# A change to a kernel

A Trainium2 kernel in Tile for eight cores. Each change is traced through the code before it is run; then its result is given, and at the end why.

## The inputs

From the reference program:

~~~python
kernel_name = 'mk_conv_seq_d1_conv_nhwc96_r2_b53883'
~~~

The reference program's inputs, by name, type and shape, before any split over the cores:

~~~text
x: bfloat16 [4, 128, 128, 48]
L0_conv_norm1_g: bfloat16 [48]
L0_conv_norm1_b: bfloat16 [48]
L0_conv_qkv_w: bfloat16 [48, 144]
L0_conv_qkv_b: bfloat16 [144]
L0_conv_proj_w: bfloat16 [48, 48]
L0_conv_proj_b: bfloat16 [48]
L0_conv_rel_bias_table: bfloat16 [225, 3]
L0_conv_norm2_g: bfloat16 [48]
L0_conv_norm2_b: bfloat16 [48]
L0_conv_fc1_w: bfloat16 [48, 192]
L0_conv_fc1_b: bfloat16 [192]
L0_conv_fc2_w: bfloat16 [192, 48]
L0_conv_fc2_b: bfloat16 [48]
~~~

## The kernel

This version passes the check below.

~~~python
import concourse.bass as bass
from concourse import mybir
from concourse.libnrt import PhysicalAddress, get_dma_mask_from_physical, logical_to_physical_core_id
from concourse.masks import make_identity
BF = mybir.dt.bfloat16
F32 = mybir.dt.float32
OP = mybir.AluOpType
ACTF = mybir.ActivationFunctionType
AX = mybir.AxisListType.X
ENG = mybir.EngineType
NCH = 4
PIX = 16
C = 48
def input_shard_spec():
    return {"x": (("core_a", "core_b"), "hbm", None, None)}
def _phys(arm, r):
    base = arm.logical - arm.logical % 8
    return logical_to_physical_core_id(base + r, arm.node_id_4, trn_type="TRN2")
def fl(ap):
    return ap.rearrange("p a b -> p (a b)")
class K:
    pass
def prep_loads(tc, k, ins):
    nc = tc.nc
    p = k.const
    k.wqkv_bf = p.tile([49, 144], BF, name="wqkv_bf")
    k.w1_bf = p.tile([49, 192], BF, name="w1_bf")
    k.gb = p.tile([49, 4], BF, name="gb")
    k.wpb = p.tile([128, 2, C], BF, name="wpb")
    k.b2 = p.tile([128, 2, C], BF, name="b2")
    k.w2a = p.tile([128, C], BF, name="w2a")
    k.w2b = p.tile([128, 2, C], BF, name="w2b")
    k.brev = p.tile([128, 8, 24], BF, name="brev")
    k.bias = p.tile([128, 3, 64], BF, name="bias")
    v = nc.vector
    v.memset(k.gb[:], 1.0)
    v.memset(k.wpb[:], 0.0)
    v.memset(k.b2[:], 0.0)
    v.memset(k.w2b[:], 0.0)
    q1, q2 = nc.scalar, nc.gpsimd
    row = lambda ap: ap.unsqueeze(0)
    col = lambda ap: ap.unsqueeze(1)
    q1.dma_start(out=k.wqkv_bf[0:48, :], in_=ins["L0_conv_qkv_w"][:, :])
    q1.dma_start(out=k.wqkv_bf[48:49, :], in_=row(ins["L0_conv_qkv_b"][:]))
    q2.dma_start(out=k.gb[0:48, 0:1], in_=col(ins["L0_conv_norm1_g"][:]))
    q2.dma_start(out=k.gb[0:48, 1:2], in_=col(ins["L0_conv_norm1_b"][:]))
    tab = ins["L0_conv_rel_bias_table"]
    for par in range(2):
        for mi in range(8):
            src = bass.AP(tab[:, :].tensor, tab[:, :].offset + mi * 3, [[45, 8], [45, 8], [1, 24]])
            (q1 if mi % 2 else nc.sync).dma_start(out=k.brev[par * 64 + mi * 8:par * 64 + mi * 8 + 8, :, :], in_=src)
    q2.dma_start(out=k.gb[0:48, 2:3], in_=col(ins["L0_conv_norm2_g"][:]))
    q2.dma_start(out=k.gb[0:48, 3:4], in_=col(ins["L0_conv_norm2_b"][:]))
    q2.dma_start(out=k.w1_bf[0:48, :], in_=ins["L0_conv_fc1_w"][:, :])
    q2.dma_start(out=k.w1_bf[48:49, :], in_=row(ins["L0_conv_fc1_b"][:]))
    for h in range(2):
        b = 64 * h
        q1.dma_start(out=k.wpb[b:b + 48, h, :], in_=ins["L0_conv_proj_w"][:, :])
        q1.dma_start(out=k.wpb[b + 48:b + 49, h, :], in_=row(ins["L0_conv_proj_b"][:]))
        q2.dma_start(out=k.b2[b + 48:b + 49, h, :], in_=row(ins["L0_conv_fc2_b"][:]))
        q2.dma_start(out=k.w2b[b:b + 64, h, :], in_=ins["L0_conv_fc2_w"][128:192, :])
    q2.dma_start(out=k.w2a[:, :], in_=ins["L0_conv_fc2_w"][0:128, :])
def prep_compute(tc, k):
    nc = tc.nc
    p, v, g, t = k.const, nc.vector, nc.gpsimd, nc.tensor
    k.idf = p.tile([64, 64], F32, name="idf")
    make_identity(nc, k.idf[:])
    k.idb = p.tile([128, 128], BF, name="idb")
    make_identity(nc, k.idb[:])
    k.jj = p.tile([128, 2, 64], BF, name="jj")
    g.memset(k.jj[:], 0.0)
    for par in range(2):
        a = k.jj[64 * par:64 * par + 64, :, :]
        g.affine_select(out=a, in_=a, compare_op=OP.not_equal, fill=1.0, base=-63,
                        pattern=[[0, 2], [1, 64]], channel_multiplier=1)
    k.mhalf = p.tile([128, PIX], F32, name="mhalf")
    v.memset(k.mhalf[:], -0.5)
    G = p.tile([49, 2, 2, 64], F32, name="G")
    v.memset(G[:], 0.0)
    for n in range(2):
        for h in range(2):
            v.tensor_scalar(out=G[:, n, h, 0:49], in0=k.idf[0:49, 0:49], scalar1=k.gb[:, 2 * n:2 * n + 1], scalar2=None, op0=OP.mult)
            v.tensor_copy(out=G[0:48, n, h, 48:49], in_=k.gb[0:48, 2 * n + 1:2 * n + 2])
    wqkv = p.tile([49, 144], F32, name="wqkv")
    v.tensor_copy(out=wqkv[:], in_=k.wqkv_bf[:])
    ps = k.psm.tile([128, 512], F32, name="pm")
    t.matmul(ps[:, 0:144], lhsT=fl(G[:, 0, :, :]), rhs=wqkv[:], start=True, stop=True)
    k.wvb = p.tile([128, 2, C], BF, name="wvb")
    v.memset(k.wvb[:], 0.0)
    for h in range(2):
        v.tensor_copy(out=k.wvb[64 * h:64 * h + 64, h, :], in_=ps[64 * h:64 * h + 64, 96:144])
    wqk = p.tile([64, 96], F32, name="wqk")
    v.tensor_copy(out=wqk[:], in_=ps[0:64, 0:96])
    ps2 = k.psm.tile([128, 512], F32, name="pm")
    for i in range(6):
        t.transpose(ps2[0:16, 64 * i:64 * i + 64], wqk[:, 16 * i:16 * i + 16], k.idf[:])
    wT = p.tile([16, 2, 3, 2, 64], F32, name="wT")
    for d in range(2):
        v.tensor_copy(out=wT[:, :, :, d, :], in_=ps2[0:16, 0:384].rearrange("p (a h c) -> p a h c", a=2, h=3))
    ps3 = k.psm.tile([128, 512], F32, name="pm")
    for h in range(3):
        t.matmul(ps3[:, 64 * h:64 * h + 64], lhsT=fl(wT[:, 0, h, :, :]), rhs=wT[:, 1, h, 0, :], start=True, stop=True)
    k.AB = p.tile([128, 3, 2, 64], BF, name="AB")
    v.memset(k.AB[:], 0.0)
    for h in range(2):
        v.tensor_scalar(out=k.AB[64 * h:64 * h + 64, :, h, :], in0=ps3[64 * h:64 * h + 64, 0:192].rearrange("p (h c) -> p h c", h=3),
                        scalar1=0.25, scalar2=None, op0=OP.mult)
    v.tensor_copy(out=k.bias[:].rearrange("p h (i j) -> p i j h", i=8), in_=k.brev[:].rearrange("p i (j h) -> p i j h", j=8))
    k.G = G
def prep_mlp(tc, k):
    nc = tc.nc
    p, v, t = k.const, nc.vector, nc.tensor
    w1 = p.tile([49, 192], F32, name="w1")
    v.tensor_copy(out=w1[:], in_=k.w1_bf[:])
    ps = k.psm.tile([128, 512], F32, name="pm")
    t.matmul(ps[:, 0:192], lhsT=fl(k.G[:, 1, :, :]), rhs=w1[:], start=True, stop=True)
    k.w1q = p.tile([128, 2, 128], BF, name="w1q")
    k.w1b = p.tile([128, 2, 64], BF, name="w1b")
    v.memset(k.w1q[:], 0.0)
    v.memset(k.w1b[:], 0.0)
    for h in range(2):
        s = slice(64 * h, 64 * h + 64)
        v.tensor_copy(out=k.w1q[s, h, :], in_=ps[s, 0:128])
        v.tensor_copy(out=k.w1b[s, h, :], in_=ps[s, 128:192])
    rs = p.tile([128, 2], F32, name="rs")
    v.tensor_reduce(out=rs[:], in_=k.wpb[:], op=OP.add, axis=AX)
    v.tensor_scalar(out=rs[:], in0=rs[:], scalar1=1.0 / C, scalar2=None, op0=OP.mult)
    k.wpc = p.tile([128, 2, C], BF, name="wpc")
    v.tensor_tensor(out=k.wpc[:], in0=k.wpb[:], in1=rs[:].unsqueeze(2).broadcast_to([128, 2, C]), op=OP.subtract)
    k.wpf = p.tile([128, 2, C], BF, name="wpf")
    v.tensor_tensor(out=k.wpf[:], in0=k.wpb[:], in1=k.b2[:], op=OP.add)
def ln1(tc, k, c, eng):
    nc = tc.nc
    v, g, w = nc.vector, nc.gpsimd, k.work
    px = slice(PIX * c, PIX * c + PIX)
    xs, xc = k.xs[:, px, :], k.xc[:, px, :]
    s1 = w.tile([128, PIX], F32, name="s1")
    v.tensor_reduce(out=s1[:], in_=xs, op=OP.add, axis=AX)
    v.tensor_scalar(out=s1[:], in0=s1[:], scalar1=1.0 / C, scalar2=None, op0=OP.mult)
    bc = lambda a: a[:].unsqueeze(2).broadcast_to([128, PIX, C])
    eng.tensor_tensor(out=xc, in0=xs, in1=bc(s1), op=OP.subtract)
    sq = w.tile([128, PIX, C], BF, name="sq")
    eng.tensor_tensor(out=sq[:], in0=xc, in1=xc, op=OP.mult)
    ss = w.tile([128, PIX], F32, name="ss")
    v.tensor_reduce(out=ss[:], in_=sq[:], op=OP.add, axis=AX)
    v.tensor_scalar(out=ss[:], in0=ss[:], scalar1=1.0 / C, scalar2=1e-5, op0=OP.mult, op1=OP.add)
    rstd = w.tile([128, PIX], F32, name="rstd")
    g.tensor_tensor(out=rstd[:], in0=ss[:], in1=k.mhalf[:], op=OP.pow)
    eng.tensor_tensor(out=k.xn[:, c].rearrange("p j a e -> p a j e")[:, :, :, 0:C], in0=xc.rearrange("p (a j) e -> p a j e", a=2),
                      in1=rstd[:].rearrange("p (a j) -> p a j", a=2).unsqueeze(3).broadcast_to([128, 2, 8, C]), op=OP.mult)
def attn(tc, k, c, ycopy):
    nc = tc.nc
    v, a, t, w = nc.vector, nc.scalar, nc.tensor, k.work
    pT = k.psm.tile([128, 8, 128], BF, name="pb")
    for j in range(8):
        t.transpose(pT[:, j, :], fl(k.xn[:, c, j]), k.idb[:])
    xT = w.tile([128, 8, 2, 8, 8], BF, name="xT")
    pTv = pT[:].rearrange("p j (s w i) -> p s w j i", s=2, w=8)
    for sd in range(2):
        v.tensor_copy(out=xT[:, :, sd], in_=pTv[:, sd])
    xTw = xT[:].rearrange("p w s j i -> p w (s j i)")
    y = w.tile([128, 3, 8, 2, 64], BF, name="y")
    n = 0
    for jh in range(2):
        for h in range(3):
            py = k.psm.tile([128, 512], F32, name="pm")
            t.matmul(py[:], lhsT=fl(k.AB[:, h, :, :]), rhs=xTw[:, 4 * jh:4 * jh + 4, :], start=True, stop=True)
            o = y[:, h, 4 * jh:4 * jh + 4].rearrange("p a b c -> p (a b c)")
            if ycopy[n]:
                a.copy(out=o, in_=py[:])
            else:
                v.tensor_copy(out=o, in_=py[:])
            n += 1
    vt = k.vt[c % 2]
    for hf in range(2):
        pv = k.psm.tile([128, 512], F32, name="pm")
        for w4 in range(4):
            t.matmul(pv[:, 96 * w4:96 * w4 + 96], lhsT=xTw[:, 4 * hf + w4, :], rhs=k.wvb[:], start=True, stop=True)
        v.tensor_copy(out=vt[:, 8 * hf:8 * hf + 8, :, 0:16], in_=pv[:, 0:384].rearrange("p (a h d) -> p a h d", a=8, h=3))
    PT = w.tile([128, 2, 8, 3, 64], BF, name="PT")
    for gr in range(4):
        S = k.pss.tile([128, 2, 512], F32, name="S")
        for par in range(2):
            r = slice(64 * par, 64 * par + 64)
            t.matmul(S[:, par, 0:384], lhsT=fl(k.jj[r, :, :]),
                     rhs=k.bias[r].rearrange("p h n -> p (h n)").unsqueeze(1).broadcast_to([64, 2, 192]), start=True, stop=False)
        for wi in range(2):
            for s in range(2):
                for par in range(2):
                    r = slice(64 * par, 64 * par + 64)
                    wr = 2 * gr + wi
                    t.matmul(S[64 * s:64 * s + 64, par, 192 * wi:192 * wi + 192], lhsT=xTw[r, wr, 64 * s:64 * s + 64],
                             rhs=y[r, :, wr, s, :].rearrange("p h (j i) -> p h i j", j=8),
                             start=False, stop=(wi == 1))
        a.activation(out=PT[:, :, 2 * gr:2 * gr + 2].rearrange("p a w h n -> p a (w h n)"), in_=S[:, :, 0:384], func=ACTF.Exp)
    o = k.ot[c % 2]
    for s in range(2):
        O = k.psm.tile([128, 512], F32, name="pm")
        r = slice(64 * s, 64 * s + 64)
        for w4 in range(4):
            for par in range(2):
                for h in range(3):
                    for wp in range(2):
                        wr = 2 * w4 + wp
                        b = (w4 * 2 + par) * 51 + h * 17
                        t.matmul(O[64 * wp:64 * wp + 64, b:b + 17], lhsT=PT[r, par, wr, h, :], rhs=vt[r, 2 * wr + par, h, :],
                                 start=True, stop=True)
        Ov = O[:, 0:408].rearrange("p (a h d) -> p a h d", a=8, h=3)
        rl = k.rl[:, c, s]
        v.reciprocal(out=rl, in_=Ov[:, :, :, 16])
        v.tensor_tensor(out=o[:, s].rearrange("p a b e -> p (a b) e")[:, :, 0:48].rearrange("p a (h d) -> p a h d", h=3),
                        in0=Ov[:, :, :, 0:16], in1=rl.unsqueeze(3).broadcast_to([128, 8, 3, 16]), op=OP.mult)
    pO = k.psm.tile([128, 8, 128], BF, name="pb")
    for s in range(2):
        for w4 in range(4):
            t.transpose(pO[:, 4 * s + w4, :], o[:, s, w4].rearrange("p a e -> p (a e)"), k.idb[:])
    OT = k.keep.tile([128, 8, 128], BF, name="OT")
    v.tensor_copy(out=OT[:], in_=pO[:])
    return fl(OT[:]).rearrange("p (t j) -> p j t", j=8)
def mlp(tc, k, c, OTv):
    nc = tc.nc
    v, a, t, w, g = nc.vector, nc.scalar, nc.tensor, k.work, nc.gpsimd
    xcv = k.xc[:].rearrange("p (w j) e -> p w j e", j=8)
    xsv = k.xs[:].rearrange("p (w j) e -> p w j e", j=8)
    rsv = k.res[:].rearrange("p (w j) e -> p w j e", j=8)
    x2n = k.x2n[c % 2]
    pT = k.psm.tile([128, 8, 128], BF, name="pb")
    x2T = w.tile([128, 8, 128], BF, name="x2T")
    G1 = w.tile([128, 2, 2, 512], BF, name="G1")
    G2 = w.tile([128, 2, 512], BF, name="G2")
    H2 = None
    for jh in range(2):
        js = slice(4 * jh, 4 * jh + 4)
        X = k.psm.tile([128, 2, 4, 64], F32, name="pm")
        Xf = X[:].rearrange("p a b e -> p (a b e)")[:, 0:384].rearrange("p (a b e) -> p a b e", a=2, b=4)
        t.matmul(Xf, lhsT=k.idb[:], rhs=xcv[:, 2 * c:2 * c + 2, js, :], start=True, stop=False)
        for j in range(4):
            t.matmul(Xf[:, :, j, :], lhsT=OTv[:, 4 * jh + j], rhs=k.wpc[:], start=False, stop=(j == 3))
        sq = w.tile([128, 2, 4, C], BF, name="sq2")
        a.activation(out=sq[:], in_=Xf, func=ACTF.Square)
        ss = w.tile([128, 2, 4], F32, name="ss2")
        v.tensor_reduce(out=ss[:], in_=sq[:], op=OP.add, axis=AX)
        v.tensor_scalar(out=ss[:], in0=ss[:], scalar1=1.0 / C, scalar2=1e-5, op0=OP.mult, op1=OP.add)
        rstd = w.tile([128, 2, 4], F32, name="rstd2")
        g.tensor_tensor(out=rstd[:], in0=ss[:], in1=k.mhalf[:, 0:8].rearrange("p (a b) -> p a b", a=2), op=OP.pow)
        v.tensor_tensor(out=x2n[:, js, :, 0:C].rearrange("p j a e -> p a j e"), in0=Xf,
                        in1=rstd[:].unsqueeze(3).broadcast_to([128, 2, 4, C]), op=OP.mult)
        for j in range(4):
            t.transpose(pT[:, 4 * jh + j, :], x2n[:, 4 * jh + j].rearrange("p a e -> p (a e)"), k.idb[:])
        v.tensor_copy(out=x2T[:, js, :], in_=pT[:, js, :])
        H1 = k.pss.tile([128, 2, 512], F32, name="S")
        for q in range(2):
            t.matmul(H1[:, q, :], lhsT=k.w1q[:, q, :], rhs=x2T[:, js, :], start=True, stop=True)
        a.activation(out=G1[:, jh], in_=H1[:], func=ACTF.Gelu)
    H2 = k.pss.tile([128, 2, 512], F32, name="S")
    for jh in range(2):
        t.matmul(H2[:, jh, :], lhsT=fl(k.w1b[:]), rhs=x2T[:, 4 * jh:4 * jh + 4, :], start=True, stop=True)
    a.activation(out=G2[:], in_=H2[:], func=ACTF.Gelu)
    for jh in range(2):
        js = slice(4 * jh, 4 * jh + 4)
        Y = k.psm.tile([128, 512], F32, name="pm")
        Yf = Y[:, 0:384].rearrange("p (a b e) -> p a b e", a=2, b=4)
        t.matmul(Yf, lhsT=k.idb[:], rhs=xsv[:, 2 * c:2 * c + 2, js, :], start=True, stop=False)
        for j in range(4):
            t.matmul(Yf[:, :, j, :], lhsT=OTv[:, 4 * jh + j], rhs=k.wpf[:], start=False, stop=False)
            ts = slice(128 * j, 128 * j + 128)
            for q in range(2):
                t.matmul(Yf[:, q, j, :], lhsT=G1[:, jh, q, ts], rhs=k.w2a[:], start=False, stop=False)
            t.matmul(Yf[:, :, j, :], lhsT=G2[:, jh, ts], rhs=k.w2b[:], start=False, stop=(j == 3))
        v.tensor_copy(out=rsv[:, 2 * c:2 * c + 2, js, :], in_=Yf)
def ship(tc, k, cc, c, out):
    nc = tc.nc
    px = slice(PIX * c, PIX * c + PIX)
    of = out.rearrange("b (q h) w c -> (b q) h w c", q=2)
    for arm in tc.SwitchCoreId([ENG.Pool, ENG.SP], n=256):
        rank = arm.logical % 8
        dst = _phys(arm, 0)
        pa = PhysicalAddress.from_phys(dst)
        if rank != 0:
            mask = get_dma_mask_from_physical(arm.pa.phys, dst)
            cc.remote_dma(out_ap=k.every[:, rank - 1, px, :].rearrange("p a b -> p (a b)"), in_ap=k.res[:, px, :].rearrange("p a b -> p (a b)"),
                          remote_sem=cc.sems[c], pid=pa.pnc, routing_id=pa.rid, dma_engine_mask=mask)
        else:
            if c == 0:
                cc.wait_entry_barrier(synchronizes=[k.every[:]])
            tot = sum(bin(get_dma_mask_from_physical(_phys(arm, s), dst)).count("1") for s in range(1, 8))
            cc.wait_inc(cc.sems[c], tot, acquire=[k.every[:, :, px, :]])
            for sd in range(2):
                h = slice(64 * sd, 64 * sd + 64)
                wx = slice(64 * sd + PIX * c, 64 * sd + PIX * c + PIX)
                nc.sync.dma_start(out=of[0][:, wx, :], in_=k.res[h, px, :])
                for r in range(1, 8):
                    nc.sync.dma_start(out=of[r][:, wx, :], in_=k.every[h, r - 1, px, :])
def kernel(tc, ins, outs):
    nc = tc.nc
    k = K()
    x = ins["x"]
    with tc.sbuf_pool(name="const", bufs=1) as k.const, tc.sbuf_pool(name="work", bufs=2) as k.work, \
            tc.sbuf_pool(name="keep", bufs=4) as k.keep, \
            tc.psum_pool(name="pss", bufs=2) as k.pss, tc.psum_pool(name="psm", bufs=2) as k.psm:
        p = k.const
        k.xs = p.tile([128, 64, C], BF, name="xs")
        k.xc = p.tile([128, 64, C], BF, name="xc")
        k.xn = p.tile([128, NCH, 8, 2, 64], BF, name="xn")
        k.res = p.tile([128, 64, C], BF, name="res")
        k.every = p.tile([128, 7, 64, C], BF, name="every")
        k.rl = p.tile([128, NCH, 2, 8, 3], F32, name="rl")
        k.vt = [p.tile([128, 16, 3, 17], BF, name="vt%d" % i) for i in range(2)]
        k.ot = [p.tile([128, 2, 4, 2, 64], BF, name="ot%d" % i) for i in range(2)]
        k.x2n = [p.tile([128, 8, 2, 64], BF, name="x2n%d" % i) for i in range(2)]
        for c in range(NCH):
            px = slice(PIX * c, PIX * c + PIX)
            for sd in range(2):
                nc.sync.dma_start(out=k.xs[64 * sd:64 * sd + 64, px, :], in_=x[0, :, 64 * sd + PIX * c:64 * sd + PIX * c + PIX, :])
        with tc.collective(replica_groups=[list(range(8))], shared_outs=[k.every[:]], sems=NCH) as cc:
            prep_loads(tc, k, ins)
            nc.vector.memset(k.xn[:].rearrange("p c j a e -> p (c j a) e")[:, :, 48:64], 1.0)
            for i in range(2):
                nc.vector.memset(k.vt[i][:, :, :, 16:17], 1.0)
                nc.vector.memset(k.ot[i][:, :, :, :, 48:64], 1.0)
                nc.vector.memset(k.x2n[i][:, :, :, 48:64], 1.0)
            prep_compute(tc, k)
            ln1(tc, k, 0, nc.vector)
            for c in range(1, NCH):
                ln1(tc, k, c, nc.gpsimd)
            OT = {}
            for half in range(2):
                for c in (2 * half, 2 * half + 1):
                    OT[c] = attn(tc, k, c, [0, 1, 0, 1, 0, 1])
                if half == 0:
                    prep_mlp(tc, k)
                for c in (2 * half, 2 * half + 1):
                    mlp(tc, k, c, OT[c])
                    ship(tc, k, cc, c, outs[0])
~~~

## The check

Each version is built for the chip and then run in the instruction-level simulator with its race detector on. The run must end, and the outputs must be finite and agree with the reference within bounds. A version can fail by a data race, a semaphore race, a deadlock, NaN or inf, wrong values, a read of memory that it has not written, or a refusal by the build. The simulator fills memory that was never written with NaN and refuses most reads of bytes that still belong to an earlier tile. Tile gives a tile its slot at its first write; tiles of one tag take their slots in the order in which the code first writes them, while other ready work may be reordered; a deadlock over slots is found when the kernel is built. The race detector takes semaphore waits and drains, with what follows from them, as order. Queue order serves between TensorE's matmuls and transposes, except in the row-tile case below; on another engine it does not order a compute instruction's write after an earlier compute instruction's read, whatever the distance. It also counts as data races, when nothing orders them, two engines on one PSUM bank and 32-partition quadrant, reads included; two matmuls from different row tiles of one tiling mode into one bank and quadrant; and two Pool instructions in which different Q7 cores both read or both write the same 16 partitions, the cores being counted from each operand's start partition. A wait on an engine's compute instruction covers its earlier compute instructions. Most reads of SBUF or PSUM bytes last written under another tensor's name are refused, padding included.

## Change 1, to the kernel above

~~~diff
--- before.py
+++ after.py
@@ -22,136 +22,161 @@
     pass
 def prep_loads(tc, k, ins):
     nc = tc.nc
-    p = k.const
+    p, g = k.const, nc.gpsimd
     k.wqkv_bf = p.tile([49, 144], BF, name="wqkv_bf")
     k.w1_bf = p.tile([49, 192], BF, name="w1_bf")
     k.gb = p.tile([49, 4], BF, name="gb")
-    k.wpb = p.tile([128, 2, C], BF, name="wpb")
-    k.b2 = p.tile([128, 2, C], BF, name="b2")
+    k.wp1 = p.tile([49, C], BF, name="wp1")
+    k.b2r = p.tile([49, C], BF, name="b2r")
     k.w2a = p.tile([128, C], BF, name="w2a")
-    k.w2b = p.tile([128, 2, C], BF, name="w2b")
-    k.brev = p.tile([128, 8, 24], BF, name="brev")
-    k.bias = p.tile([128, 3, 64], BF, name="bias")
-    v = nc.vector
-    v.memset(k.gb[:], 1.0)
-    v.memset(k.wpb[:], 0.0)
-    v.memset(k.b2[:], 0.0)
-    v.memset(k.w2b[:], 0.0)
-    q1, q2 = nc.scalar, nc.gpsimd
+    k.w2r = p.tile([64, C], BF, name="w2r")
+    k.brev = p.tile([64, 8, 45], BF, name="brev")
+    q = nc.sync
     row = lambda ap: ap.unsqueeze(0)
     col = lambda ap: ap.unsqueeze(1)
-    q1.dma_start(out=k.wqkv_bf[0:48, :], in_=ins["L0_conv_qkv_w"][:, :])
-    q1.dma_start(out=k.wqkv_bf[48:49, :], in_=row(ins["L0_conv_qkv_b"][:]))
-    q2.dma_start(out=k.gb[0:48, 0:1], in_=col(ins["L0_conv_norm1_g"][:]))
-    q2.dma_start(out=k.gb[0:48, 1:2], in_=col(ins["L0_conv_norm1_b"][:]))
-    tab = ins["L0_conv_rel_bias_table"]
-    for par in range(2):
-        for mi in range(8):
-            src = bass.AP(tab[:, :].tensor, tab[:, :].offset + mi * 3, [[45, 8], [45, 8], [1, 24]])
-            (q1 if mi % 2 else nc.sync).dma_start(out=k.brev[par * 64 + mi * 8:par * 64 + mi * 8 + 8, :, :], in_=src)
-    q2.dma_start(out=k.gb[0:48, 2:3], in_=col(ins["L0_conv_norm2_g"][:]))
-    q2.dma_start(out=k.gb[0:48, 3:4], in_=col(ins["L0_conv_norm2_b"][:]))
-    q2.dma_start(out=k.w1_bf[0:48, :], in_=ins["L0_conv_fc1_w"][:, :])
-    q2.dma_start(out=k.w1_bf[48:49, :], in_=row(ins["L0_conv_fc1_b"][:]))
-    for h in range(2):
-        b = 64 * h
-        q1.dma_start(out=k.wpb[b:b + 48, h, :], in_=ins["L0_conv_proj_w"][:, :])
-        q1.dma_start(out=k.wpb[b + 48:b + 49, h, :], in_=row(ins["L0_conv_proj_b"][:]))
-        q2.dma_start(out=k.b2[b + 48:b + 49, h, :], in_=row(ins["L0_conv_fc2_b"][:]))
-        q2.dma_start(out=k.w2b[b:b + 64, h, :], in_=ins["L0_conv_fc2_w"][128:192, :])
-    q2.dma_start(out=k.w2a[:, :], in_=ins["L0_conv_fc2_w"][0:128, :])
+    x = ins["x"]
+    xv = x.rearrange("b h (s w) c -> s (b h) (w c)", s=2)
+    n0 = PIX * C
+    q.dma_start(out=k.xs[:, 0:PIX, :], in_=xv[:, :, 0:n0])
+    a2 = nc.scalar
+    a2.dma_start(out=k.wqkv_bf[0:48, :], in_=ins["L0_conv_qkv_w"][:, :])
+    q.dma_start(out=k.gb[0:48, 0:1], in_=col(ins["L0_conv_norm1_g"][:]))
+    a2.dma_start(out=k.gb[0:48, 1:2], in_=col(ins["L0_conv_norm1_b"][:]))
+    q.dma_start(out=k.wqkv_bf[48:49, :], in_=row(ins["L0_conv_qkv_b"][:]))
+    tab = ins["L0_conv_rel_bias_table"][:, :]
+    w = 7 * 45 + 24
+    src = bass.AP(tab.tensor, tab.offset, [[3, 8], [45, 8], [1, w]])
+    q.dma_start(out=k.brev[:].rearrange("p a b -> p (a b)")[:, 0:w], in_=src)
+    q.dma_start(out=k.xs[:, PIX:2 * PIX, :], in_=xv[:, :, n0:2 * n0])
+    q.dma_start(out=k.xs[:, 2 * PIX:, :], in_=xv[:, :, 2 * n0:])
+    q.dma_start(out=k.gb[0:48, 2:3], in_=col(ins["L0_conv_norm2_g"][:]))
+    q.dma_start(out=k.gb[0:48, 3:4], in_=col(ins["L0_conv_norm2_b"][:]))
+    q.dma_start(out=k.wp1[0:48, :], in_=ins["L0_conv_proj_w"][:, :])
+    q.dma_start(out=k.wp1[48:49, :], in_=row(ins["L0_conv_proj_b"][:]))
+    q.dma_start(out=k.b2r[48:49, :], in_=row(ins["L0_conv_fc2_b"][:]))
+    q.dma_start(out=k.w1_bf[0:48, :], in_=ins["L0_conv_fc1_w"][:, :])
+    q.dma_start(out=k.w1_bf[48:49, :], in_=row(ins["L0_conv_fc1_b"][:]))
+    q.dma_start(out=k.w2a[:, :], in_=ins["L0_conv_fc2_w"][0:128, :])
+    q.dma_start(out=k.w2r[:, :], in_=ins["L0_conv_fc2_w"][128:192, :])
 def prep_compute(tc, k):
     nc = tc.nc
-    p, v, g, t = k.const, nc.vector, nc.gpsimd, nc.tensor
-    k.idf = p.tile([64, 64], F32, name="idf")
-    make_identity(nc, k.idf[:])
+    p, v, g, t, a = k.const, nc.vector, nc.gpsimd, nc.tensor, nc.scalar
+    k.cm = p.tile([64, 64], F32, name="cm")
+    g.memset(k.cm[:], -1.0 / C)
+    g.affine_select(out=k.cm[:], in_=k.cm[:], compare_op=OP.not_equal, fill=1.0 - 1.0 / C, base=0, pattern=[[-1, 64]], channel_multiplier=1)
+    k.G = p.tile([49, 2, 2, 64], F32, name="G")
+    g.memset(k.G[:], 0.0)
+    g.memset(k.G[32:49, :, :, 48:49], 1.0)
     k.idb = p.tile([128, 128], BF, name="idb")
     make_identity(nc, k.idb[:])
-    k.jj = p.tile([128, 2, 64], BF, name="jj")
-    g.memset(k.jj[:], 0.0)
-    for par in range(2):
-        a = k.jj[64 * par:64 * par + 64, :, :]
-        g.affine_select(out=a, in_=a, compare_op=OP.not_equal, fill=1.0, base=-63,
-                        pattern=[[0, 2], [1, 64]], channel_multiplier=1)
-    k.mhalf = p.tile([128, PIX], F32, name="mhalf")
-    v.memset(k.mhalf[:], -0.5)
-    G = p.tile([49, 2, 2, 64], F32, name="G")
-    v.memset(G[:], 0.0)
-    for n in range(2):
-        for h in range(2):
-            v.tensor_scalar(out=G[:, n, h, 0:49], in0=k.idf[0:49, 0:49], scalar1=k.gb[:, 2 * n:2 * n + 1], scalar2=None, op0=OP.mult)
-            v.tensor_copy(out=G[0:48, n, h, 48:49], in_=k.gb[0:48, 2 * n + 1:2 * n + 2])
+    k.mhalf = p.tile([128, 64], F32, name="mhalf")
+    g.memset(k.mhalf[:], -0.5)
+    g.memset(k.xn[:].rearrange("p c j a e -> p (c j a) e")[:, :, 48:64], 1.0)
+    jj = p.tile([64, 2, 64], BF, name="jj")
+    g.memset(jj[:], 0.0)
+    g.affine_select(out=jj[:], in_=jj[:], compare_op=OP.not_equal, fill=1.0, base=-63, pattern=[[0, 2], [1, 64]], channel_multiplier=1)
+    k.ii = p.tile([128, 2, 64], BF, name="ii")
+    for i in range(2):
+        for j in range(2):
+            r = slice(64 * i, 64 * i + 64)
+            g.tensor_copy(out=k.ii[r, j, :], in_=k.idb[r, r])
+    k.AB = p.tile([128, 3, 2, 64], BF, name="AB")
+    g.memset(k.AB[:], 0.0)
+    k.wvb = p.tile([128, 2, C], BF, name="wvb")
+    g.memset(k.wvb[:], 0.0)
+    for i in range(2):
+        g.memset(k.vt[i][:, :, :, 16:17], 1.0)
+        g.memset(k.ot[i][:, :, :, :, 48:64], 1.0)
+        g.memset(k.x2n[i][:, :, :, 48:64], 1.0)
     wqkv = p.tile([49, 144], F32, name="wqkv")
-    v.tensor_copy(out=wqkv[:], in_=k.wqkv_bf[:])
+    a.copy(out=wqkv[:], in_=k.wqkv_bf[:])
+    scale_rows(tc, k, 0)
     ps = k.psm.tile([128, 512], F32, name="pm")
-    t.matmul(ps[:, 0:144], lhsT=fl(G[:, 0, :, :]), rhs=wqkv[:], start=True, stop=True)
-    k.wvb = p.tile([128, 2, C], BF, name="wvb")
-    v.memset(k.wvb[:], 0.0)
+    t.matmul(ps[:, 0:C], lhsT=fl(k.G[:, 0, :, :]), rhs=wqkv[:, 96:144], start=True, stop=True)
+    ps2 = k.pss.tile([128, 2, 512], F32, name="S")
+    for i in range(6):
+        t.matmul(ps2[0:16, i // 3, 128 * (i % 3):128 * (i % 3) + 128], lhsT=wqkv[:, 16 * i:16 * i + 16], rhs=fl(k.G[:, 0, :, :]), start=True, stop=True)
+    wT = p.tile([16, 2, 3, 2, 64], F32, name="wT")
+    a.copy(out=wT[:].rearrange("p a b c d -> p a (b c d)"), in_=ps2[0:16, :, 0:384])
     for h in range(2):
-        v.tensor_copy(out=k.wvb[64 * h:64 * h + 64, h, :], in_=ps[64 * h:64 * h + 64, 96:144])
-    wqk = p.tile([64, 96], F32, name="wqk")
-    v.tensor_copy(out=wqk[:], in_=ps[0:64, 0:96])
-    ps2 = k.psm.tile([128, 512], F32, name="pm")
-    for i in range(6):
-        t.transpose(ps2[0:16, 64 * i:64 * i + 64], wqk[:, 16 * i:16 * i + 16], k.idf[:])
-    wT = p.tile([16, 2, 3, 2, 64], F32, name="wT")
-    for d in range(2):
-        v.tensor_copy(out=wT[:, :, :, d, :], in_=ps2[0:16, 0:384].rearrange("p (a h c) -> p a h c", a=2, h=3))
+        a.copy(out=k.wvb[64 * h:64 * h + 64, h, :], in_=ps[64 * h:64 * h + 64, 0:C])
     ps3 = k.psm.tile([128, 512], F32, name="pm")
     for h in range(3):
         t.matmul(ps3[:, 64 * h:64 * h + 64], lhsT=fl(wT[:, 0, h, :, :]), rhs=wT[:, 1, h, 0, :], start=True, stop=True)
-    k.AB = p.tile([128, 3, 2, 64], BF, name="AB")
-    v.memset(k.AB[:], 0.0)
     for h in range(2):
-        v.tensor_scalar(out=k.AB[64 * h:64 * h + 64, :, h, :], in0=ps3[64 * h:64 * h + 64, 0:192].rearrange("p (h c) -> p h c", h=3),
-                        scalar1=0.25, scalar2=None, op0=OP.mult)
-    v.tensor_copy(out=k.bias[:].rearrange("p h (i j) -> p i j h", i=8), in_=k.brev[:].rearrange("p i (j h) -> p i j h", j=8))
-    k.G = G
+        a.activation(out=k.AB[64 * h:64 * h + 64, :, h, :], in_=ps3[64 * h:64 * h + 64, 0:192].rearrange("p (h c) -> p h c", h=3),
+                     func=ACTF.Copy, scale=0.25)
+    pb = k.psm.tile([128, 512], F32, name="pm")
+    t.matmul(pb[:, 0:192].rearrange("p (i e) -> p i e", i=8), lhsT=fl(jj[:]), rhs=k.brev[:, :, 0:24], start=True, stop=True)
+    a.copy(out=k.bias[:].rearrange("p h (i j) -> p i j h", i=8), in_=pb[:, 0:192].rearrange("p (i j h) -> p i j h", i=8, j=8))
+def scale_rows(tc, k, n):
+    v = tc.nc.vector
+    gf = k.const.tile([48, 2], F32, name="gf%d" % n)
+    v.tensor_copy(out=gf[:], in_=k.gb[0:48, 2 * n:2 * n + 2])
+    v.tensor_scalar(out=k.G[0:48, n, :, 0:48], in0=k.cm[0:48, 0:48].unsqueeze(1).broadcast_to([48, 2, 48]), scalar1=gf[:, 0:1], scalar2=None, op0=OP.mult)
+    v.tensor_copy(out=k.G[0:48, n, :, 48:49], in_=gf[:, 1:2].unsqueeze(1).broadcast_to([48, 2, 1]))
 def prep_mlp(tc, k):
     nc = tc.nc
-    p, v, t = k.const, nc.vector, nc.tensor
+    p, v, t, g = k.const, nc.vector, nc.tensor, nc.gpsimd
+    scale_rows(tc, k, 1)
     w1 = p.tile([49, 192], F32, name="w1")
     v.tensor_copy(out=w1[:], in_=k.w1_bf[:])
     ps = k.psm.tile([128, 512], F32, name="pm")
     t.matmul(ps[:, 0:192], lhsT=fl(k.G[:, 1, :, :]), rhs=w1[:], start=True, stop=True)
-    k.w1q = p.tile([128, 2, 128], BF, name="w1q")
+    k.w1q = p.tile([128, 128], BF, name="w1q")
     k.w1b = p.tile([128, 2, 64], BF, name="w1b")
-    v.memset(k.w1q[:], 0.0)
-    v.memset(k.w1b[:], 0.0)
+    g.memset(k.w1b[:], 0.0)
+    v.tensor_copy(out=k.w1q[:], in_=ps[:, 0:128])
     for h in range(2):
         s = slice(64 * h, 64 * h + 64)
-        v.tensor_copy(out=k.w1q[s, h, :], in_=ps[s, 0:128])
         v.tensor_copy(out=k.w1b[s, h, :], in_=ps[s, 128:192])
-    rs = p.tile([128, 2], F32, name="rs")
-    v.tensor_reduce(out=rs[:], in_=k.wpb[:], op=OP.add, axis=AX)
+    rs = p.tile([49, 1], F32, name="rs")
+    v.tensor_reduce(out=rs[:], in_=k.wp1[:], op=OP.add, axis=AX)
     v.tensor_scalar(out=rs[:], in0=rs[:], scalar1=1.0 / C, scalar2=None, op0=OP.mult)
     k.wpc = p.tile([128, 2, C], BF, name="wpc")
-    v.tensor_tensor(out=k.wpc[:], in0=k.wpb[:], in1=rs[:].unsqueeze(2).broadcast_to([128, 2, C]), op=OP.subtract)
+    g.memset(k.wpc[:], 0.0)
     k.wpf = p.tile([128, 2, C], BF, name="wpf")
-    v.tensor_tensor(out=k.wpf[:], in0=k.wpb[:], in1=k.b2[:], op=OP.add)
-def ln1(tc, k, c, eng):
-    nc = tc.nc
-    v, g, w = nc.vector, nc.gpsimd, k.work
-    px = slice(PIX * c, PIX * c + PIX)
+    g.memset(k.wpf[:], 0.0)
+    k.w2b = p.tile([128, 2, C], BF, name="w2b")
+    g.memset(k.w2b[:], 0.0)
+    for h in range(2):
+        r = slice(64 * h, 64 * h + 49)
+        v.tensor_scalar(out=k.wpc[r, h, :], in0=k.wp1[:], scalar1=rs[:], scalar2=None, op0=OP.subtract)
+        v.tensor_tensor(out=k.wpf[r, h, :], in0=k.wp1[:], in1=k.b2r[:], op=OP.add)
+        v.tensor_copy(out=k.w2b[64 * h:64 * h + 64, h, :], in_=k.w2r[:])
+def ln1(tc, k, c0, c1, eng):
+    nc = tc.nc
+    v, g, a, w = nc.vector, nc.gpsimd, nc.scalar, k.work
+    n = (c1 - c0) * PIX
+    px = slice(PIX * c0, PIX * c1)
     xs, xc = k.xs[:, px, :], k.xc[:, px, :]
-    s1 = w.tile([128, PIX], F32, name="s1")
-    v.tensor_reduce(out=s1[:], in_=xs, op=OP.add, axis=AX)
-    v.tensor_scalar(out=s1[:], in0=s1[:], scalar1=1.0 / C, scalar2=None, op0=OP.mult)
-    bc = lambda a: a[:].unsqueeze(2).broadcast_to([128, PIX, C])
-    eng.tensor_tensor(out=xc, in0=xs, in1=bc(s1), op=OP.subtract)
-    sq = w.tile([128, PIX, C], BF, name="sq")
-    eng.tensor_tensor(out=sq[:], in0=xc, in1=xc, op=OP.mult)
-    ss = w.tile([128, PIX], F32, name="ss")
-    v.tensor_reduce(out=ss[:], in_=sq[:], op=OP.add, axis=AX)
-    v.tensor_scalar(out=ss[:], in0=ss[:], scalar1=1.0 / C, scalar2=1e-5, op0=OP.mult, op1=OP.add)
-    rstd = w.tile([128, PIX], F32, name="rstd")
-    g.tensor_tensor(out=rstd[:], in0=ss[:], in1=k.mhalf[:], op=OP.pow)
-    eng.tensor_tensor(out=k.xn[:, c].rearrange("p j a e -> p a j e")[:, :, :, 0:C], in0=xc.rearrange("p (a j) e -> p a j e", a=2),
-                      in1=rstd[:].rearrange("p (a j) -> p a j", a=2).unsqueeze(3).broadcast_to([128, 2, 8, C]), op=OP.mult)
+    s1 = k.s1[:, px]
+    sq = k.const.tile([128, n, C], F32, name="sq%d" % c0)
+    for c in range(c0, c1):
+        b = (c - c0) * PIX
+        cx = slice(PIX * c, PIX * c + PIX)
+        a.activation(out=sq[:, b:b + PIX, :], in_=k.xs[:, cx, :], func=ACTF.Square)
+        v.tensor_reduce(out=k.s1[:, cx], in_=k.xs[:, cx, :], op=OP.add, axis=AX)
+        v.tensor_reduce(out=k.ss[:, cx], in_=sq[:, b:b + PIX, :], op=OP.add, axis=AX)
+    ss = k.ss[:, px]
+    mu2 = w.tile([128, n], F32, name="mu2")
+    v.tensor_scalar(out=s1, in0=s1, scalar1=1.0 / C, scalar2=None, op0=OP.mult)
+    v.tensor_tensor(out=mu2[:], in0=s1, in1=s1, op=OP.mult)
+    v.tensor_scalar(out=ss, in0=ss, scalar1=1.0 / C, scalar2=1e-5, op0=OP.mult, op1=OP.add)
+    v.tensor_tensor(out=ss, in0=ss, in1=mu2[:], op=OP.subtract)
+    g.tensor_tensor(out=k.rstd[:, px], in0=ss, in1=k.mhalf[:, 0:n], op=OP.pow)
+    for c in range(c0, c1):
+        cx = slice(PIX * c, PIX * c + PIX)
+        (eng if c else v).tensor_tensor(out=k.xn[:, c].rearrange("p j a e -> p a j e")[:, :, :, 0:C],
+                                        in0=k.xs[:, cx, :].rearrange("p (a j) e -> p a j e", a=2),
+                                        in1=k.rstd[:, cx].rearrange("p (a j) -> p a j", a=2).unsqueeze(3).broadcast_to([128, 2, 8, C]), op=OP.mult)
+def center(tc, k, c):
+    cx = slice(PIX * c, PIX * c + PIX)
+    tc.nc.gpsimd.tensor_tensor(out=k.xc[:, cx, :], in0=k.xs[:, cx, :], in1=k.s1[:, cx].unsqueeze(2).broadcast_to([128, PIX, C]), op=OP.subtract)
 def attn(tc, k, c, ycopy):
     nc = tc.nc
     v, a, t, w = nc.vector, nc.scalar, nc.tensor, k.work
-    pT = k.psm.tile([128, 8, 128], BF, name="pb")
+    pT = k.pst.tile([128, 8, 128], BF, name="pb")
     for j in range(8):
         t.transpose(pT[:, j, :], fl(k.xn[:, c, j]), k.idb[:])
     xT = w.tile([128, 8, 2, 8, 8], BF, name="xT")
@@ -182,7 +207,7 @@
         S = k.pss.tile([128, 2, 512], F32, name="S")
         for par in range(2):
             r = slice(64 * par, 64 * par + 64)
-            t.matmul(S[:, par, 0:384], lhsT=fl(k.jj[r, :, :]),
+            t.matmul(S[:, par, 0:384], lhsT=fl(k.ii[r, :, :]),
                      rhs=k.bias[r].rearrange("p h n -> p (h n)").unsqueeze(1).broadcast_to([64, 2, 192]), start=True, stop=False)
         for wi in range(2):
             for s in range(2):
@@ -210,64 +235,74 @@
         v.reciprocal(out=rl, in_=Ov[:, :, :, 16])
         v.tensor_tensor(out=o[:, s].rearrange("p a b e -> p (a b) e")[:, :, 0:48].rearrange("p a (h d) -> p a h d", h=3),
                         in0=Ov[:, :, :, 0:16], in1=rl.unsqueeze(3).broadcast_to([128, 8, 3, 16]), op=OP.mult)
-    pO = k.psm.tile([128, 8, 128], BF, name="pb")
+    pO = k.pst.tile([128, 8, 128], BF, name="pb")
     for s in range(2):
         for w4 in range(4):
             t.transpose(pO[:, 4 * s + w4, :], o[:, s, w4].rearrange("p a e -> p (a e)"), k.idb[:])
     OT = k.keep.tile([128, 8, 128], BF, name="OT")
     v.tensor_copy(out=OT[:], in_=pO[:])
     return fl(OT[:]).rearrange("p (t j) -> p j t", j=8)
-def mlp(tc, k, c, OTv):
+def mlp_a(tc, k, c, OTv):
     nc = tc.nc
     v, a, t, w, g = nc.vector, nc.scalar, nc.tensor, k.work, nc.gpsimd
     xcv = k.xc[:].rearrange("p (w j) e -> p w j e", j=8)
-    xsv = k.xs[:].rearrange("p (w j) e -> p w j e", j=8)
-    rsv = k.res[:].rearrange("p (w j) e -> p w j e", j=8)
     x2n = k.x2n[c % 2]
-    pT = k.psm.tile([128, 8, 128], BF, name="pb")
-    x2T = w.tile([128, 8, 128], BF, name="x2T")
-    G1 = w.tile([128, 2, 2, 512], BF, name="G1")
-    G2 = w.tile([128, 2, 512], BF, name="G2")
-    H2 = None
+    ss = w.tile([128, 2, 2, 4], F32, name="ss2")
+    rstd = w.tile([128, 2, 2, 4], F32, name="rstd2")
+    Xs = []
     for jh in range(2):
         js = slice(4 * jh, 4 * jh + 4)
-        X = k.psm.tile([128, 2, 4, 64], F32, name="pm")
-        Xf = X[:].rearrange("p a b e -> p (a b e)")[:, 0:384].rearrange("p (a b e) -> p a b e", a=2, b=4)
+        X = k.psm.tile([128, 512], F32, name="pm")
+        Xf = X[:, 0:384].rearrange("p (a b e) -> p a b e", a=2, b=4)
+        Xs.append(Xf)
         t.matmul(Xf, lhsT=k.idb[:], rhs=xcv[:, 2 * c:2 * c + 2, js, :], start=True, stop=False)
         for j in range(4):
             t.matmul(Xf[:, :, j, :], lhsT=OTv[:, 4 * jh + j], rhs=k.wpc[:], start=False, stop=(j == 3))
         sq = w.tile([128, 2, 4, C], BF, name="sq2")
         a.activation(out=sq[:], in_=Xf, func=ACTF.Square)
-        ss = w.tile([128, 2, 4], F32, name="ss2")
-        v.tensor_reduce(out=ss[:], in_=sq[:], op=OP.add, axis=AX)
-        v.tensor_scalar(out=ss[:], in0=ss[:], scalar1=1.0 / C, scalar2=1e-5, op0=OP.mult, op1=OP.add)
-        rstd = w.tile([128, 2, 4], F32, name="rstd2")
-        g.tensor_tensor(out=rstd[:], in0=ss[:], in1=k.mhalf[:, 0:8].rearrange("p (a b) -> p a b", a=2), op=OP.pow)
-        v.tensor_tensor(out=x2n[:, js, :, 0:C].rearrange("p j a e -> p a j e"), in0=Xf,
-                        in1=rstd[:].unsqueeze(3).broadcast_to([128, 2, 4, C]), op=OP.mult)
+        v.tensor_reduce(out=ss[:, jh], in_=sq[:], op=OP.add, axis=AX)
+    ssf, rsf = ss[:].rearrange("p a b c -> p (a b c)"), rstd[:].rearrange("p a b c -> p (a b c)")
+    v.tensor_scalar(out=ssf, in0=ssf, scalar1=1.0 / C, scalar2=1e-5, op0=OP.mult, op1=OP.add)
+    g.tensor_tensor(out=rsf, in0=ssf, in1=k.mhalf[:, 0:16], op=OP.pow)
+    pT = k.pst.tile([128, 8, 128], BF, name="pb")
+    x2T = k.work.tile([128, 8, 128], BF, name="x2T")
+    for jh in range(2):
+        js = slice(4 * jh, 4 * jh + 4)
+        v.tensor_tensor(out=x2n[:, js, :, 0:C].rearrange("p j a e -> p a j e"), in0=Xs[jh],
+                        in1=rstd[:, jh].unsqueeze(3).broadcast_to([128, 2, 4, C]), op=OP.mult)
         for j in range(4):
             t.transpose(pT[:, 4 * jh + j, :], x2n[:, 4 * jh + j].rearrange("p a e -> p (a e)"), k.idb[:])
-        v.tensor_copy(out=x2T[:, js, :], in_=pT[:, js, :])
+    v.tensor_copy(out=x2T[:], in_=pT[:])
+    return x2T
+def mlp_b(tc, k, c, OTv, x2T):
+    nc = tc.nc
+    v, a, t, w = nc.vector, nc.scalar, nc.tensor, k.work
+    xsv = k.xs[:].rearrange("p (w j) e -> p w j e", j=8)
+    rsv = k.res[:].rearrange("p (w j) e -> p w j e", j=8)
+    G1 = w.tile([128, 2, 2, 512], BF, name="G1")
+    G2 = w.tile([128, 2, 512], BF, name="G2")
+    for jh in range(2):
+        js = slice(4 * jh, 4 * jh + 4)
         H1 = k.pss.tile([128, 2, 512], F32, name="S")
         for q in range(2):
-            t.matmul(H1[:, q, :], lhsT=k.w1q[:, q, :], rhs=x2T[:, js, :], start=True, stop=True)
+            t.matmul(H1[:, q, :], lhsT=k.w1q[64 * q:64 * q + 64, :], rhs=x2T[64 * q:64 * q + 64, js, :], start=True, stop=True)
         a.activation(out=G1[:, jh], in_=H1[:], func=ACTF.Gelu)
-    H2 = k.pss.tile([128, 2, 512], F32, name="S")
-    for jh in range(2):
-        t.matmul(H2[:, jh, :], lhsT=fl(k.w1b[:]), rhs=x2T[:, 4 * jh:4 * jh + 4, :], start=True, stop=True)
-    a.activation(out=G2[:], in_=H2[:], func=ACTF.Gelu)
+        if jh == 0:
+            H2 = k.pss.tile([128, 2, 512], F32, name="S")
+            for jj in range(2):
+                t.matmul(H2[:, jj, :], lhsT=fl(k.w1b[:]), rhs=x2T[:, 4 * jj:4 * jj + 4, :], start=True, stop=True)
+            a.activation(out=G2[:], in_=H2[:], func=ACTF.Gelu)
     for jh in range(2):
         js = slice(4 * jh, 4 * jh + 4)
         Y = k.psm.tile([128, 512], F32, name="pm")
         Yf = Y[:, 0:384].rearrange("p (a b e) -> p a b e", a=2, b=4)
-        t.matmul(Yf, lhsT=k.idb[:], rhs=xsv[:, 2 * c:2 * c + 2, js, :], start=True, stop=False)
         for j in range(4):
-            t.matmul(Yf[:, :, j, :], lhsT=OTv[:, 4 * jh + j], rhs=k.wpf[:], start=False, stop=False)
+            t.matmul(Yf[:, :, j, :], lhsT=OTv[:, 4 * jh + j], rhs=k.wpf[:], start=(j == 0), stop=False)
             ts = slice(128 * j, 128 * j + 128)
             for q in range(2):
                 t.matmul(Yf[:, q, j, :], lhsT=G1[:, jh, q, ts], rhs=k.w2a[:], start=False, stop=False)
             t.matmul(Yf[:, :, j, :], lhsT=G2[:, jh, ts], rhs=k.w2b[:], start=False, stop=(j == 3))
-        v.tensor_copy(out=rsv[:, 2 * c:2 * c + 2, js, :], in_=Yf)
+        v.tensor_tensor(out=rsv[:, 2 * c:2 * c + 2, js, :], in0=Yf, in1=xsv[:, 2 * c:2 * c + 2, js, :], op=OP.add)
 def ship(tc, k, cc, c, out):
     nc = tc.nc
     px = slice(PIX * c, PIX * c + PIX)
@@ -285,19 +320,17 @@
                 cc.wait_entry_barrier(synchronizes=[k.every[:]])
             tot = sum(bin(get_dma_mask_from_physical(_phys(arm, s), dst)).count("1") for s in range(1, 8))
             cc.wait_inc(cc.sems[c], tot, acquire=[k.every[:, :, px, :]])
+            nc.sync.dma_start(out=out.rearrange("b (q h) (s w) c -> (b q) s h (w c)", q=2, s=2)[0][:, :, PIX * c * C:(PIX * c + PIX) * C],
+                              in_=k.res[:, px, :])
             for sd in range(2):
-                h = slice(64 * sd, 64 * sd + 64)
-                wx = slice(64 * sd + PIX * c, 64 * sd + PIX * c + PIX)
-                nc.sync.dma_start(out=of[0][:, wx, :], in_=k.res[h, px, :])
-                for r in range(1, 8):
-                    nc.sync.dma_start(out=of[r][:, wx, :], in_=k.every[h, r - 1, px, :])
+                nc.sync.dma_start(out=of[1:8, :, 64 * sd + PIX * c:64 * sd + PIX * c + PIX, :].rearrange("r h w c -> h r (w c)"),
+                                  in_=k.every[64 * sd:64 * sd + 64, :, px, :].rearrange("p r w c -> p r (w c)"))
 def kernel(tc, ins, outs):
     nc = tc.nc
     k = K()
-    x = ins["x"]
     with tc.sbuf_pool(name="const", bufs=1) as k.const, tc.sbuf_pool(name="work", bufs=2) as k.work, \
             tc.sbuf_pool(name="keep", bufs=4) as k.keep, \
-            tc.psum_pool(name="pss", bufs=2) as k.pss, tc.psum_pool(name="psm", bufs=2) as k.psm:
+            tc.psum_pool(name="pss", bufs=2) as k.pss, tc.psum_pool(name="psm", bufs=3) as k.psm, tc.psum_pool(name="pst", bufs=1) as k.pst:
         p = k.const
         k.xs = p.tile([128, 64, C], BF, name="xs")
         k.xc = p.tile([128, 64, C], BF, name="xc")
@@ -305,30 +338,29 @@
         k.res = p.tile([128, 64, C], BF, name="res")
         k.every = p.tile([128, 7, 64, C], BF, name="every")
         k.rl = p.tile([128, NCH, 2, 8, 3], F32, name="rl")
+        k.s1 = p.tile([128, 64], F32, name="s1")
+        k.ss = p.tile([128, 64], F32, name="ss")
+        k.rstd = p.tile([128, 64], F32, name="rstd")
+        k.bias = p.tile([128, 3, 64], BF, name="bias")
         k.vt = [p.tile([128, 16, 3, 17], BF, name="vt%d" % i) for i in range(2)]
         k.ot = [p.tile([128, 2, 4, 2, 64], BF, name="ot%d" % i) for i in range(2)]
         k.x2n = [p.tile([128, 8, 2, 64], BF, name="x2n%d" % i) for i in range(2)]
-        for c in range(NCH):
-            px = slice(PIX * c, PIX * c + PIX)
-            for sd in range(2):
-                nc.sync.dma_start(out=k.xs[64 * sd:64 * sd + 64, px, :], in_=x[0, :, 64 * sd + PIX * c:64 * sd + PIX * c + PIX, :])
+        prep_loads(tc, k, ins)
         with tc.collective(replica_groups=[list(range(8))], shared_outs=[k.every[:]], sems=NCH) as cc:
-            prep_loads(tc, k, ins)
-            nc.vector.memset(k.xn[:].rearrange("p c j a e -> p (c j a) e")[:, :, 48:64], 1.0)
-            for i in range(2):
-                nc.vector.memset(k.vt[i][:, :, :, 16:17], 1.0)
-                nc.vector.memset(k.ot[i][:, :, :, :, 48:64], 1.0)
-                nc.vector.memset(k.x2n[i][:, :, :, 48:64], 1.0)
             prep_compute(tc, k)
-            ln1(tc, k, 0, nc.vector)
-            for c in range(1, NCH):
-                ln1(tc, k, c, nc.gpsimd)
-            OT = {}
+            ln1(tc, k, 0, 1, nc.vector)
+            ln1(tc, k, 1, 2, nc.gpsimd)
+            ln1(tc, k, 2, 4, nc.gpsimd)
+            for c in range(NCH):
+                center(tc, k, c)
+            prep_mlp(tc, k)
+            OT, st = {}, {}
             for half in range(2):
-                for c in (2 * half, 2 * half + 1):
+                cs = (2 * half, 2 * half + 1)
+                for c in cs:
                     OT[c] = attn(tc, k, c, [0, 1, 0, 1, 0, 1])
-                if half == 0:
-                    prep_mlp(tc, k)
-                for c in (2 * half, 2 * half + 1):
-                    mlp(tc, k, c, OT[c])
+                for c in cs:
+                    st[c] = mlp_a(tc, k, c, OT[c])
+                for c in cs:
+                    mlp_b(tc, k, c, OT[c], st[c])
                     ship(tc, k, cc, c, outs[0])
~~~

### Trace

1. The diff, in order.
- `prep_loads`: `wpb`, `b2`, zeroed `w2b` and the `gb` memset go; `wp1`, `b2r` [49,48] and `w2r` [64,48] come; `brev` becomes [64,8,45]; the `xs` loads become three DMAs; the four vector memsets are dropped.
- `prep_compute`: centering matrix `cm`, `G` and the constants on Pool, `ii` in place of `jj` for S, `bias` through a matmul into `pm`.
- `scale_rows`: new, fills `G[0:48, n]` through `gf0`/`gf1`.
- `prep_mlp`: `w1q` [128,128], `wpc`/`wpf`/`w2b` built from `wp1`, `b2r`, `w2r`.
- `ln1`/`center`: variance from E[x²] minus mean², `xn` uncentered, `xc` on Pool.
- `attn`: `pb` moves to pool `pst`.
- `mlp_a`/`mlp_b`: split, H1 with K=64 row tiles, residual added by VectorE.
- `ship`: output DMAs merged.
- `kernel`: psm 3 buffers, pst 1, loads before the collective, `prep_mlp` ahead of `attn`.

2. `brev`: does the matmul read past what the DMA wrote? `w = 7 * 45 + 24` = 339 of 360 elements per partition. The read `k.brev[:, :, 0:24]` covers i·45 to i·45+23; i=0 gives 0..23, i=3 gives 135..158, i=7 gives 315..338. All lie below 339. The source's last element is 21+315+338 = 674, the end of a table whose row pitch is 45 (15·15·3 = 675). Partition order 8·mi+a with offsets 3·mi+45·a is the old one. `jj` with base -63 reverses 64 partitions twice over, and `ii` then passes `bias` unreversed, so the reversal happens once as before. This closes.

3. `G` and `gb`: with the `gb` memset gone, is row 48 read? `scale_rows` reads `k.gb[0:48, 2 * n:2 * n + 2]`, and each of the four columns gets a 48-row DMA. `G` is zeroed whole; `G[32:49, :, :, 48:49]` becomes 1.0, then rows 0..47 of column 48 take the beta. So row 48, column 48 stays 1. The product is g_m·w_m minus the mean of g·w, which supplies the centering that `xn` lost. Values hold.

4. The two Pool writes of `G`: could different Q7 cores collide? From start 0, core 2 owns partitions 32..47; from start 32, core 0 does. The Trainium skill's GPSIMD page says consecutive Pool instructions are no barrier between cores. The bytes of column 48 overlap, so Tile records a write-after-write dependency and its generated waits order the pair. The `ii[64:128]` copies read `idb` after a tracked write, again ordered. Later disjoint Pool accesses rest on generated waits that are not printed.

5. PSUM space: pss is 2 × 4 KiB = 4 banks, `pm` 3 × 2 KiB = 3 banks, `pb` 8·128·2 bytes = 1 bank. The total is 8 of 8. It fits.

6. Can slots deadlock? In `mlp_a`, `Xs` holds two of three `pm` slots until the x2n multiplies; those need only `rstd`, which needs both Squares, both already possible. With one `pb` slot, pT is first written after the earlier pO has been copied to OT. `x2T` has two slots, used by c=0 and c=1; c=2 comes after `mlp_b(0)` in the code. In `mlp_b` the S tiles come in order H1, H2, H1, each freed by its own Gelu. No cycle.

7. H1 row tiles: q=0 uses partitions 0..63 and q=1 64..127. Do they share a bank? `H1[:, q, :]` is 512 fp32 = 2 KiB, so each q has its own bank. In Y, the first matmul with `start=(j == 0)` clears the bank; j=1 finds its columns' bits clear and overwrites, then the rest accumulate. The Trainium skill's PSUM page gives just this first_mm rule for disjoint columns. Correct.

8. `wp1`, `w2r`, `w2a`: `wp1[0:48]` and `[48:49]` are both loaded, so `rs` and `wpc` read 49 written rows. `w2r[:, :]` is loaded whole. The copies into partitions 64.. keep both SBUF tensor inputs at start 0. Fine.

9. `b2r`: who writes rows 0..47? The tile is `p.tile([49, C], BF, name="b2r")`. Its only writer is `q.dma_start(out=k.b2r[48:49, :], in_=row(ins["L0_conv_fc2_b"][:]))`, 1 row × 48 elements. The old `v.memset(k.b2[:], 0.0)` that zeroed the rest is gone, and `g` in `p, g = k.const, nc.gpsimd` of `prep_loads` is used by nothing there. The reader is `v.tensor_tensor(out=k.wpf[r, h, :], in0=k.wp1[:], in1=k.b2r[:], op=OP.add)`, all 49 rows, for h=0 and h=1. Row 0 is unwritten, row 24 is unwritten, row 47 is unwritten, row 48 is the bias. So 48·48 elements are read without a write on every core and every schedule. Pool `const` has one buffer and this name has one tile, so no earlier content supplies zeros. Unstopped, NaN would enter `wpf[0:48, 0]` and `wpf[64:112, 1]` and then every Y.

10. Remaining places. `k.bias`, `s1`, `ss`, `rstd` are filled over all 64 columns by the three `ln1` calls before `center` and `attn` read them. `wT` is written in full from 2 × 384 columns. `k.every` keeps its entry barrier and `wait_inc`. In `ship`, eight ranks map to `of[0]` and `of[1:8]` with the same pixel range. No earlier failure appears.

11. Forecast: the doubtful Pool ordering is only possible, while the `b2r` read is certain and comes in `prep_mlp`, ahead of any output. The expected first failure is the read of never-written rows 0..47 of `b2r`; NaN downstream would be its consequence.

Verdict before the run: it reads memory that it has not written, or goes out of bounds (chance of passing: 3 in 100).

### Result

The version read memory that it had not written, or went out of bounds.

~~~text
concourse.bass_interp.WorkerFailure: Worker process crashed during simulation: 1 (exit code 1), 2 (exit code 1), 3 (exit code 1), 4 (exit code 1), 5 (exit code 1), 6 (exit code 1), 7 (exit code 1), 8 (exit code 1)
Worker 1 raised RuntimeError: Attempt to read data for sbuf tensor b2r_132 (id: 26) accessed memory that's partially uninitialized
(The other workers' errors are in this exception's `raised`, and on stderr.)
~~~

## Trying a fix

Step 9 of the trace found this. The tensor `b2r_132` in Worker 1's message is the [49, 48] tile `b2r`: the DMA fills only row 48, and `k.b2r[:]` in `prep_mlp` reads rows 0 to 47 unwritten. A zero fill at its allocation supplies them.

~~~diff
--- before.py
+++ after.py
@@ -29,4 +29,5 @@
     k.wp1 = p.tile([49, C], BF, name="wp1")
     k.b2r = p.tile([49, C], BF, name="b2r")
+    g.memset(k.b2r[:], 0.0)
     k.w2a = p.tile([128, C], BF, name="w2a")
     k.w2r = p.tile([64, C], BF, name="w2r")
~~~

The memset writes all 49 rows, and the later DMA replaces row 48 after a tracked write-after-write wait, so `wpf` receives the projection weights plus zero and the summed bias row. No tile or PSUM bank is added. The remaining risk is a fault that the early stop hid, above all between Pool instructions whose operands start at partitions 32 or 64 and their neighbours; this weighs moderately. Chance of passing: 83 in 100.

The patched version passed the check.

The run confirms that the zero fill closes the fault and that no second one fails this check; the patched version was not run on a chip. It cures the fault: rows 0 to 47 now hold the zeros that `wpf` needs. It adds one order: the load of row 48 on the sync queue waits for the Pool memset. By the code, filling `k.b2r[0:48, :]` alone would also serve, with no bytes shared with that load (not run).

## Why change 1 failed

The deciding rule, that never-written memory may as a rule not be read, is the check's. The old kernel was protected by `v.memset(k.b2[:], 0.0)`, which the change dropped together with `b2`. A chip could be harmed too: by the code, whatever SBUF held is added to the projection weights in `wpf` and reaches every `Yf` (not run).

The trace in hindsight. Step 9 decided it, and the result bears it out. Recounted, the 339 of 360 elements and the table end 674 in step 2 and the eight banks of step 5 hold. Step 10 is false on one point: `k.bias` is filled by the `a.copy` out of `pb` in `prep_compute`, not by the three `ln1` calls, which fill `s1`, `ss` and `rstd`. Its conclusion still holds, since that copy writes all of `bias` before `attn` reads it. The pass of the patched version shows that the Pool ordering left open in step 4, on generated waits that are not printed, does not fail this check, and that the slots of step 6 do not deadlock.

To carry over. When a change drops a fill, or puts an unfilled tile in place of a filled one, compare the elements that the remaining writes cover with those that each later read takes, and find who now writes the rest.
